# A change to a kernel

A Trainium2 kernel in Tile for eight cores. Each change is traced through the code before it is run; then its result is given, and at the end why.

## The inputs

From the reference program:

~~~python
kernel_name = 'mk_conv_attn_hybrid_d2_conv_nhwc96_acec33'
~~~

The reference program's inputs, by name, type and shape, before any split over the cores:

~~~text
x: bfloat16 [8, 64, 64, 96]
L0_conv_in_proj_w: bfloat16 [384, 96]
L0_conv_conv_w: bfloat16 [192, 1, 3, 3]
L0_conv_conv_b: bfloat16 [192]
L0_conv_x_proj_w: bfloat16 [4, 38, 192]
L0_conv_dt_proj_w: bfloat16 [4, 192, 6]
L0_conv_dt_proj_b: bfloat16 [4, 192]
L0_conv_A_logs: bfloat16 [768, 16]
L0_conv_Ds: bfloat16 [768]
L0_conv_ln_g: bfloat16 [192]
L0_conv_ln_b: bfloat16 [192]
L0_conv_out_proj_w: bfloat16 [96, 192]
L1_attn_Wqkv: bfloat16 [96, 288]
L1_attn_bqkv: bfloat16 [288]
L1_attn_Wff: bfloat16 [96, 96]
L1_attn_bff: bfloat16 [96]
L1_ffn_W1: bfloat16 [384, 96]
L1_ffn_b1: bfloat16 [384]
L1_ffn_W2: bfloat16 [96, 384]
L1_ffn_b2: bfloat16 [96]
~~~

## The kernel

This version passes the check below. Parts that the changes do not touch are left out, as marked.

~~~python
import concourse.bass as bass
from concourse import mybir
from concourse.masks import make_identity
BF = mybir.dt.bfloat16
F16 = mybir.dt.float16
F32 = mybir.dt.float32
U16 = mybir.dt.uint16
ACT = mybir.ActivationFunctionType
OP = mybir.AluOpType
AX = mybir.AxisListType
PSUM = bass.MemoryType.PSUM
DRAM = bass.MemoryType.DRAM
L = 4096
HL = 2048
D = 192
def input_shard_spec():
    return {"x": (("core_a", "core_b", "hbm"), None, None, None)}
def bc(ap, shape):
    return ap.to_broadcast(shape)
def kernel(tc, ins, outs):
    nc = tc.nc
    x_d = ins["x"][0].rearrange("h w c -> (h w) c")
    out_d = outs[0]
    from contextlib import ExitStack
    with ExitStack() as top:
        cst = top.enter_context(tc.tile_pool(name="cst", bufs=1))
        drm = top.enter_context(tc.tile_pool(name="drm", bufs=1, space=DRAM))
        main_stack = top.enter_context(ExitStack())
        identf = cst.tile([128, 128], F32, name="identf")
        make_identity(nc, identf[:])
        ident = cst.tile([128, 128], BF, name="ident")
        nc.vector.tensor_copy(ident[:], identf[:])
        sel = cst.tile([128, 16, 8, 16], BF, name="sel")
        nc.gpsimd.tensor_copy(
            sel[:], bc(ident[:].rearrange("p (g j) -> p g j", g=16).unsqueeze(3), [128, 16, 8, 16]))
        self_f = cst.tile([128, 8], F32, name="self_f")
        nc.vector.tensor_reduce(self_f[:], identf[:].rearrange("p (j n) -> p j n", n=16), axis=AX.X, op=OP.add)
        selY = cst.tile([128, 8], BF, name="selY")
        nc.vector.tensor_copy(selY[:], self_f[:])
        eighth = cst.tile([128, 128], BF, name="eighth")
        nc.vector.memset(eighth[:], 0.125)
        mhalf = cst.tile([128, 32], F32, name="mhalf")
        nc.vector.memset(mhalf[:], -0.5)
        acol = cst.tile([128, 96], F32, name="acol")
        dtb = cst.tile([128, 6], F32, name="dtb")
        wbcA = cst.tile([128, 4, 256], BF, name="wbcA")
        wbcB = cst.tile([128, 2, 256], BF, name="wbcB")
        wdA = cst.tile([128, 4, 128], BF, name="wdA")
        wdB = cst.tile([128, 2, 128], BF, name="wdB")
        wdA2 = cst.tile([128, 2, 128], BF, name="wdA2")
        wdB2 = cst.tile([128, 128], BF, name="wdB2")
        diagA = cst.tile([128, 128], BF, name="diagA")
        diagB = cst.tile([128, 64], BF, name="diagB")
        def quant(v):
            u = v.bitcast(U16)
            nc.vector.tensor_scalar(out=u, in0=u, scalar1=3221225472.0, scalar2=3221225472.0, op0=OP.add,
                                    op1=OP.subtract)
        idh = cst.tile([128, 128], F16, name="idh")
        nc.gpsimd.tensor_copy(idh[:], identf[:])
        wo1 = cst.tile([128, 96], BF, name="wo1")
        wo2 = cst.tile([64, 96], BF, name="wo2")
        lgf = cst.tile([128, 4], F32, name="lgf")
        wq = cst.tile([97, 288], BF, name="wq")
        wff = cst.tile([96, 96], BF, name="wff")
        bff = cst.tile([1, 96], BF, name="bff")
        wqTb = cst.tile([96, 97], BF, name="wqTb")
        maskb = cst.tile([96, 96], BF, name="maskb")
        w1T = cst.tile([96, 384], F16, name="w1T")
        w2T = cst.tile([128, 3, 96], F16, name="w2T")
        b1q = cst.tile([128, 3], F32, name="b1q")
        b2q = cst.tile([128, 96], F16, name="b2q")
        wzT = cst.tile([96, 192], BF, name="wzT")
        y13D = drm.tile([L, D], BF, name="y13D")
        xnD = drm.tile([96, L], BF, name="xnD")
        duD = [[drm.tile([128, L], BF, name=f"duD{p}{t}") for t in range(3)] for p in range(2)]
        big = main_stack.enter_context(tc.tile_pool(name="big", bufs=1))
        X13A = big.tile([128, 2, HL], BF, name="X13A", tag="xb0")
        X13B = big.tile([128, 2, HL], BF, name="X13B", tag="xb1")
        X02A = big.tile([128, 2, HL], BF, name="X02A")
        X02B = big.tile([128, 2, HL], BF, name="X02B")
        with tc.tile_pool(name="pro", bufs=1) as pro, tc.tile_pool(name="pps", bufs=1, space=PSUM) as pps:
            xl = pro.tile([128, 4, 8, 96], BF, name="xl")
# ... lines 83 to 85 left out
            winA = pro.tile([128, 96], BF, name="winA")
            winB = pro.tile([128, 96], BF, name="winB")
            wz1 = pro.tile([128, 96], BF, name="wz1")
            wz2 = pro.tile([64, 96], BF, name="wz2")
# ... lines 90 to 96 left out
            cwA = pro.tile([128, 9], BF, name="cwA")
            cwB = pro.tile([128, 9], BF, name="cwB")
# ... lines 99 to 102 left out
            cb16 = pro.tile([128, 2], BF, name="cb16")
# ... lines 104 to 106 left out
            cbf = pro.tile([128, 2], F32, name="cbf")
            nc.vector.tensor_copy(cbf[:], cb16[:])
            def prep_tail_weights():
                wo = pro.tile([96, D], BF, name="wo")
                nc.gpsimd.dma_start(out=wo[:], in_=ins["L0_conv_out_proj_w"][:, :])
                lgb = pro.tile([128, 4], BF, name="lgb")
# ... lines 113 to 118 left out
                for a, n, w in ((0, 128, wo1), (128, 64, wo2)):
                    p = pps.tile([128, 96], BF, name="wtp", tag="tp", bufs=2)
# ... lines 121 to 126 left out
                qtp = pps.tile([96, 97], BF, name="qtp", tag="tp", bufs=2)
                nc.tensor.transpose(qtp[:], wq[:, 0:96], ident[0:97, 0:97])
                nc.vector.tensor_copy(wqTb[:], qtp[:])
                e6 = pro.tile([6, 6, 16], F32, name="e6")
                nc.vector.tensor_copy(e6[:], bc(identf[0:6, 0:6].unsqueeze(2), [6, 6, 16]))
                mkp = pps.tile([96, 96], F32, name="mkp", tag="tp", bufs=2)
# ... lines 133 to 135 left out
                w1 = pro.tile([128, 3, 96], BF, name="w1")
                nc.gpsimd.dma_start(out=w1[:], in_=ins["L1_ffn_W1"].rearrange("(a p) c -> p a c", p=128))
                w2 = pro.tile([96, 384], BF, name="w2")
                nc.gpsimd.dma_start(out=w2[:], in_=ins["L1_ffn_W2"][:, :])
                b1 = pro.tile([128, 3], BF, name="b1")
                nc.gpsimd.dma_start(out=b1[:], in_=ins["L1_ffn_b1"].rearrange("(a p) -> p a", p=128))
                b2 = pro.tile([128, 96], BF, name="b2")
                nc.gpsimd.dma_start(out=b2[:], in_=ins["L1_ffn_b2"].rearrange("(o d) -> o d", o=1).to_broadcast([128, 96]))
                b1h = pro.tile([128, 3], F16, name="b1h")
# ... lines 145 to 149 left out
                for a in range(3):
                    p = pps.tile([96, 128], BF, name="w1p", tag="tp", bufs=2)
                    nc.tensor.transpose(p[:], w1[:, a, :], ident[:])
                    nc.vector.tensor_copy(w1T[:, 128 * a:128 * a + 128], p[:])
                    p = pps.tile([128, 96], BF, name="w2p", tag="tp", bufs=2)
# ... lines 155 to 158 left out
            xp = pro.tile([96, 66, 66], BF, name="xp")
# ... lines 160 to 162 left out
            for q in range(4):
                for jg in range(2):
                    tp = pps.tile([96, 4, 128], BF, name="tp", tag="tp", bufs=2)
                    for j in range(4):
                        nc.tensor.transpose(tp[:, j, :], xl[:, q, 4 * jg + j, :], ident[:])
                    for j in range(4):
                        eng = nc.vector.tensor_copy if j % 2 else nc.scalar.copy
                        eng(xpv[:, q, 4 * jg + j], tp[:, j, :].rearrange("c (h w) -> c h w", w=8))
            st = pro.tile([96, 8, 6], F32, name="st")
            for i in range(8):
                nc.vector.bn_stats(st[:, i, :], xp[:, 1 + 8 * i:9 + 8 * i, 1:65])
            mv = pro.tile([96, 2], F32, name="mv")
            nc.vector.bn_aggr(mv[:], st[:].rearrange("p a b -> p (a b)"))
            ms = pro.tile([96, 2], F32, name="ms")
# ... lines 177 to 179 left out
            e3 = pro.tile([32, 32, 3], F32, name="e3")
            nc.vector.tensor_copy(e3[:], bc(identf[0:32, 0:32].unsqueeze(2), [32, 32, 3]))
            gmp = pps.tile([96, 96], F32, name="gmp", tag="tp", bufs=2)
            e3f = e3[:].rearrange("p a b -> p (a b)")
            nc.tensor.matmul(gmp[:], e3f, e3f, start=True, stop=True)
            gm = pro.tile([96, 96], F32, name="gm")
            nc.vector.tensor_copy(gm[:], gmp[:])
            gsp = pps.tile([96, 2], F32, name="gsp", tag="tp", bufs=2)
            nc.tensor.matmul(gsp[:], gm[:], ms[:], start=True, stop=True)
            gs = pro.tile([96, 2], F32, name="gs")
            nc.vector.tensor_scalar(out=gs[:], in0=gsp[:], scalar1=1.0 / 3.0, scalar2=None, op0=OP.mult)
            gv = pro.tile([96, 4], F32, name="gv")
            nc.vector.tensor_tensor(out=gv[:, 0:1], in0=gs[:, 0:1], in1=gs[:, 0:1], op=OP.mult)
            nc.vector.tensor_tensor(out=gv[:, 1:2], in0=gs[:, 1:2], in1=gv[:, 0:1], op=OP.subtract)
            nc.vector.tensor_scalar(out=gv[:, 1:2], in0=gv[:, 1:2], scalar1=0.0, scalar2=None, op0=OP.max)
            nc.vector.tensor_scalar(out=gv[:, 1:2], in0=gv[:, 1:2], scalar1=1e-5, scalar2=None, op0=OP.add)
            nc.gpsimd.tensor_tensor(out=gv[:, 2:3], in0=gv[:, 1:2], in1=mhalf[0:96, 0:1], op=OP.pow)
            nc.vector.tensor_scalar(out=xp[:, 1:65, 1:65], in0=xp[:, 1:65, 1:65], scalar1=gs[:, 0:1],
                                    scalar2=gv[:, 2:3], op0=OP.subtract, op1=OP.mult)
            wt = pro.tile([96, 18, 128], BF, name="wt")
            for t, (w_, c_) in enumerate(((winA, cwA), (winB, cwB))):
                sc = pro.tile([128, 9, 96], BF, name="sc", tag="sc", bufs=2)
                nc.vector.tensor_tensor(out=sc[:], in0=bc(w_[:].unsqueeze(1), [128, 9, 96]),
                                        in1=bc(c_[:].unsqueeze(2), [128, 9, 96]), op=OP.mult)
                for q in range(3):
                    wp = pps.tile([96, 3, 128], BF, name="wp", tag="tp", bufs=2)
                    for i in range(3):
                        nc.tensor.transpose(wp[:, i, :], sc[:, 3 * q + i, :], ident[:])
                    nc.vector.tensor_copy(wt[:, 9 * t + 3 * q:9 * t + 3 * q + 3, :], wp[:])
            zp = pps.tile([96, 192], BF, name="zp", tag="tp", bufs=2)
# ... lines 210 to 212 left out
            xn = pro.tile([96, 4, 8, 128], BF, name="xn")
# ... lines 214 to 217 left out
            def prep_scalars():
                al = pro.tile([96, 128], BF, name="al")
                nc.sync.dma_start(out=al[:], in_=ins["L0_conv_A_logs"].rearrange("(q j) n -> q (j n)", j=8))
                alp = pps.tile([128, 96], BF, name="alp", tag="tp", bufs=2)
                nc.tensor.transpose(alp[:], al[:], ident[0:96, 0:96])
                nc.scalar.activation(acol[:], alp[:], ACT.Exp)
                nc.vector.tensor_scalar(out=acol[:], in0=acol[:], scalar1=-1.0, scalar2=None, op0=OP.mult)
                db = ins["L0_conv_dt_proj_b"].rearrange("k d -> d k")
                dt16 = pro.tile([128, 6], BF, name="dt16")
# ... lines 227 to 232 left out
                ds16 = pro.tile([128, 8], BF, name="ds16")
# ... lines 234 to 236 left out
                dsum = pro.tile([128, 2], F32, name="dsum")
# ... lines 238 to 240 left out
            def prep_proj():
                rbc = pro.tile([38, 2, 8, 16], BF, name="rbc")
# ... lines 243 to 245 left out
                rd = pro.tile([38, 4, 192], BF, name="rd")
                nc.gpsimd.memset(rd[:], 0.0)
                dtl = pro.tile([128, 4, 6], BF, name="dtl")
                dtl2 = pro.tile([64, 4, 6], BF, name="dtl2")
# ... lines 250 to 252 left out
                for k in range(4):
                    dp = pps.tile([6, 192], BF, name="dp", tag="tp", bufs=2)
# ... lines 255 to 257 left out
                xpw = pro.tile([38, 4, 256], BF, name="xpw")
# ... lines 259 to 262 left out
                for k in range(4):
                    ph, hi = (0, k // 2) if k % 2 == 1 else (1, k // 2)
                    for t in range(2):
                        wx = pps.tile([128, 448], F32, name="wx", tag="cv", bufs=4)
# ... lines 267 to 278 left out
            for hb in range(8):
# ... lines 280 to 284 left out
                for t, (xo, xs) in enumerate(((X02A, X13A), (X02B, X13B))):
                    cp = pps.tile([128, 512], F32, name="cp", tag="cv", bufs=4)
# ... lines 287 to 298 left out
        wk = ws.enter_context(tc.tile_pool(name="wk", bufs=1, reuse_waits="tile"))
        mps = ws.enter_context(tc.tile_pool(name="mps", bufs=1, space=PSUM, reuse_waits="tile"))
        KS = ((1, 3), (0, 2))
        state = [dict(B=[None, None], C=[None, None], D=[None] * 3, T=[None, None]) for _ in range(2)]
        XS = ((X13A, X13B), (X02A, X02B))
        SLOT = {(0, "B", 0): "B0", (0, "B", 1): "B1", (0, "C", 0): "C0", (0, "C", 1): "C1",
# ... lines 305 to 308 left out
        def flat(t):
            return t[:].rearrange("p e i -> p (e i)")
        def array(ph, kind, i):
            if state[ph][kind][i] is None:
                state[ph][kind][i] = big.tile([128, L], BF, name=f"{kind}{ph}{i}", tag=SLOT[ph, kind, i])
            return state[ph][kind][i]
        def xpart(ph):
            r = slice(64 * ph, 64 * ph + 64)
            return r, flat(XS[ph][0]), flat(XS[ph][1])
        def task_bc(ph, kind, i, e, hh, eng="act"):
            k, j = KS[ph][i], "BC".index(kind)
            r, XAf, XBf = xpart(ph)
            dst = array(ph, kind, i)
            c0 = HL * e + 1024 * hh
            rp = mps.tile([128, 1024], F32, name="rp", tag="rep", bufs=2)
            for c in range(2):
                s = slice(c0 + 512 * c, c0 + 512 * c + 512)
                o = rp[:, 512 * c:512 * c + 512]
                nc.tensor.matmul(o, wbcA[:, k, 128 * j:128 * j + 128], XAf[:, s], start=True, stop=False)
                nc.tensor.matmul(o, wbcB[r, k // 2, 128 * j:128 * j + 128], XBf[r, s], start=False, stop=True)
            if eng == "act":
                nc.scalar.copy(dst[:, c0:c0 + 1024], rp[:])
            else:
                nc.vector.tensor_copy(dst[:, c0:c0 + 1024], rp[:])
        def task_d(ph, t, e, hh, eng):
            r, XAf, XBf = xpart(ph)
            dl = array(ph, "D", t)
            if t < 2:
                k = KS[ph][t]
                w1, w2, bcol = wdA[:, k, :], wdB[r, k // 2, :], k
            else:
                w1, w2, bcol = wdA2[:, ph, :], wdB2[r, :], 4 + ph
            c0 = HL * e + 1024 * hh
            s = slice(c0, c0 + 1024)
            hold = []
            def one():
                rp = mps.tile([128, 1024], F32, name="rp", tag="rep", bufs=2)
                for c in range(2):
                    q = slice(c0 + 512 * c, c0 + 512 * c + 512)
                    o = rp[:, 512 * c:512 * c + 512]
                    nc.tensor.matmul(o, w1, XAf[:, q], start=True, stop=False)
                    nc.tensor.matmul(o, w2, XBf[r, q], start=False, stop=True)
                nc.scalar.activation(dl[:, s], rp[:], ACT.Softplus, bias=dtb[:, bcol:bcol + 1])
            def two():
                du = wk.tile([128, 1024], BF, name="dut", tag="tmp", bufs=2)
                eng.tensor_tensor(out=du[:], in0=dl[:, s], in1=(XAf if t < 2 else XBf)[:, s], op=OP.mult)
                hold.append(du)
            def three():
                nc.sync.dma_start(out=duD[ph][t][:, 2048 * hh + 1024 * e:2048 * hh + 1024 * e + 1024], in_=hold[0][:])
            return one, two, three
        def task_t(ph, which, e, c, eng):
            t = e if which == 0 else 2
            s = slice(HL * e + 512 * c, HL * e + 512 * c + 512)
            hold = []
            def one():
                tmp = wk.tile([128, 2, 512], BF, name="tt", tag="tmp", bufs=2)
                p0 = 2048 * (c // 2) + 1024 * e + 512 * (c % 2)
                nc.sync.dma_start(out=tmp[:, 0, :], in_=duD[ph][t][:, p0:p0 + 512])
                eng.tensor_tensor(out=tmp[:, 1, :], in0=state[ph]["B"][e][:, s], in1=state[ph]["C"][e][:, s], op=OP.mult)
                hold.append(tmp)
            def two():
                tmp = hold[0]
                dst = array(ph, "T", which)
                ps = mps.tile([128, 1024], F32, name="rp", tag="rep", bufs=2)
                nc.tensor.matmul(ps[:, 0:512], eighth[:], tmp[:, 1, :], start=True, stop=True)
                nc.vector.tensor_tensor(out=dst[:, s], in0=ps[:, 0:512], in1=tmp[:, 0, :], op=OP.mult)
            return one, two
        ysbs = [big.tile([128, 32, D], BF, name="ysb13", tag="ysb"), None]
# ... lines 377 to 386 left out
        N = len(halves)
        NP = N // 2
        def rep_exp(u, es, dst):
            lhs, sc, Dv, o = u["rep"]
            rp = mps.tile([128, 1024], F32, name="rp", tag="rep", bufs=2)
            for c in range(2):
                for q, e in enumerate(es):
                    nc.tensor.matmul(rp[:, 512 * c:512 * c + 512], lhs, Dv[:, e, o + 512 * c:o + 512 * c + 512],
                                     start=(q == 0), stop=(q == len(es) - 1))
            nc.scalar.activation(dst[:], rp[:], ACT.Exp, scale=sc)
        def stage_a(h):
            u = halves[h]
            ph, g, d, hh = u["ph"], u["g"], u["d"], u["hh"]
            S = state[ph]
            k = KS[ph][d]
            t = d if g < 16 else 2
            r = g if g < 16 else (g - 16) + 8 * d
            o = 1024 * hh
            du = wk.tile([128, 2, 1024], BF, name="du", tag="du", bufs=3)
            nc.sync.dma_start(out=du[:].rearrange("p e i -> p (e i)"),
                              in_=bc(duD[ph][t][8 * r:8 * r + 8, 2 * o:2 * o + 2048].unsqueeze(1), [8, 16, 2048]))
            b = wk.tile([128, 2, 1024], BF, name="b", tag="b", bufs=3)
            Bv = S["B"][d][:].rearrange("p (e i) -> p e i", e=2)
            (nc.vector if h < 2 else nc.gpsimd).tensor_tensor(out=b[:], in0=du[:], in1=Bv[:, :, o:o + 1024], op=OP.mult)
            u["rep"] = (sel[:, r].rearrange("p j n -> p (j n)"), acol[:, k * 24 + g:k * 24 + g + 1],
                        S["D"][t][:].rearrange("p (e i) -> p e i", e=2), o)
            as_ = wk.tile([128, 1024], BF, name="as_", tag="as", bufs=2)
            P = wk.tile([128, 1024], BF, name="P", tag="P", bufs=4)
            rep_exp(u, (1 - d,), as_)
            rep_exp(u, (0, 1), P)
            u.update(b=b, as_=as_, P=P)
        def stage_a2(h):
            u = halves[h]
            u["af"] = wk.tile([128, 1024], BF, name="af", tag="af", bufs=4)
            rep_exp(u, (u["d"],), u["af"])
        def stage_m2(h):
            u = halves[h]
            m2 = wk.tile([128, 1024], BF, name="m2", tag="m2", bufs=2)
            nc.vector.tensor_tensor(out=m2[:], in0=u["as_"][:], in1=u["b"][:, u["d"]], op=OP.mult)
            u["m2"] = m2
        def stage_s(h):
            u = halves[h]
            sp = mps.tile([128, 1024], F32, name="sp", tag="sp", bufs=1)
            for c in range(2):
                q = slice(512 * c, 512 * c + 512)
                nc.tensor.matmul(sp[:, q], ident[:], u["b"][:, 1 - u["d"], q], start=True, stop=False)
                nc.tensor.matmul(sp[:, q], ident[:], u["m2"][:, q], start=False, stop=True)
            u["sp"] = sp
        def stage_scan(h):
            u = halves[h]
            d, o = u["d"], 1024 * u["hh"]
            s = 1 - d
            if u["n"] == 0:
                X = wk.tile([128, 2, HL + 2], BF, name="X", tag="X", bufs=2)
                z = 0 if d == 0 else HL
                nc.vector.memset(X[:, s, z:z + 1], 0.0)
            else:
                X = halves[h - 1]["X"]
            u["X"] = X
            P, sp = u["P"], u["sp"]
            xo = X[:, s, 1 - d + o:1 - d + o + 1024]
            if d == 0:
                init = 0.0 if u["n"] == 0 else X[:, s, o:o + 1]
                nc.vector.tensor_tensor_scan(xo, P[:], sp[:], init, OP.mult, OP.add)
            else:
                init = 0.0 if u["n"] == 0 else X[:, s, o + 1024:o + 1025]
                nc.vector.tensor_tensor_scan(xo[:, ::-1], P[:, ::-1], sp[:, ::-1], init, OP.mult, OP.add)
        cur = {}
        def stage_c(h):
            u = halves[h]
            d, X, o, off = u["d"], u["X"], 1024 * u["hh"], 1 - u["d"]
            f, s = d, 1 - d
            nc.vector.tensor_tensor(out=X[:, f, off + o:off + o + 1024], in0=u["af"][:],
                                    in1=X[:, s, 1 - off + o:1 - off + o + 1024], op=OP.mult)
            hC = wk.tile([128, 2, 1024], BF, name="hC", tag="hC", bufs=2)
            Cv = state[u["ph"]]["C"][d][:].rearrange("p (e i) -> p e i", e=2)
            nc.vector.tensor_tensor(out=hC[:], in0=X[:, :, off + o:off + o + 1024], in1=Cv[:, :, o:o + 1024], op=OP.mult)
            u["hC"] = hC
        def rows(o, q, r):
            a = o + 512 * q + r
            return slice(a, a + 509, 4)
        def stage_y(h):
            u = halves[h]
            ph, g, d, hh, hC = u["ph"], u["g"], u["d"], u["hh"], u["hC"]
            S = state[ph]
            gi = g % 2
            if gi == 0 and d == 0 and u["n"] == 0:
                cur["yps"] = mps.tile([128, 2, 32, 8], F32, name="yps", tag="yps", bufs=2)
# ... lines 475 to 488 left out
            T = S["T"]
# ... lines 490 to 506 left out
            if last:
# ... lines 508 to 512 left out
                if ph == 1 and g == 1:
                    ysbs[1] = big.tile([128, 32, D], BF, name="ysb02", tag="ysb")
# ... lines 515 to 518 left out
        def load_y13(i, q):
            if q == 0:
                y13h[i] = big.tile([128, 16, D], BF, name=f"y13h{i}", tag=("C1", "Dl2")[i])
            yv = y13D[:].rearrange("(w j q h) d -> w q h j d", w=8, j=8, q=4)
            for w in range(8):
                nc.sync.dma_start(out=y13h[i][w:w + 121:8, 8 * q:8 * q + 8, :], in_=yv[w, 2 * i + q])
        def task_z(q):
            hold = []
            def one():
                if q == 0:
                    zT[0] = big.tile([128, L], BF, name="zTA", tag="Dl0")
                    zT[1] = big.tile([64, L], BF, name="zTB", tag="Dl1")
                xc = wk.tile([96, 1024], BF, name="xc", tag="tmp", bufs=2)
                nc.sync.dma_start(out=xc[:], in_=xnD[:, 1024 * q:1024 * q + 1024])
                hold.append(xc)
            def two():
                for zt, a, n in ((zT[0], 0, 128), (zT[1], 128, 64)):
                    rp = mps.tile([128, 1024], F32, name="rp", tag="rep", bufs=2)
                    for c in range(2):
                        nc.tensor.matmul(rp[0:n, 512 * c:512 * c + 512], wzT[:, a:a + n],
                                         hold[0][:, 512 * c:512 * c + 512], start=True, stop=True)
                    nc.scalar.activation(zt[:, 1024 * q:1024 * q + 1024], rp[0:n, :], ACT.Silu)
            return one, two
        def load_x():
            late["x"] = big.tile([128, 4, 768], BF, name="xres", tag="B0")
            nc.sync.dma_start(out=late["x"][:], in_=x_d.rearrange("(q p j) c -> p q (j c)", q=4, p=128))
        plan = {}
        def at(h, *fns):
            plan.setdefault(h, []).extend(fns)
        def pt(fn, *a):
            return lambda: fn(*a)
        def staged(h, gaps, fns):
            for fn, gap in zip(fns, gaps):
                plan.setdefault(h + gap, []).insert(0, fn) if gap else at(h, fn)
        order = ((0, 0), (1, 0), (0, 1), (1, 1))
        rorder = ((0, 1), (1, 1), (0, 0), (1, 0))
        pool, dve = nc.gpsimd, nc.vector
        for e, hh in order[:2]:
            for fn in task_d(0, 0, e, hh, dve):
                fn()
        for e, hh in order[:2]:
            task_bc(0, "B", 0, e, hh, "dve")
        for e, hh in order[2:]:
            at(-3, *task_d(0, 0, e, hh, dve))
        for e, hh in order[2:]:
            at(-3, pt(task_bc, 0, "B", 0, e, hh, "dve"))
        for e, hh in order[:2]:
            at(-2, pt(task_bc, 0, "C", 0, e, hh, "dve"))
        for e, hh in order[2:]:
            at(-1, pt(task_bc, 0, "C", 0, e, hh, "dve"))
        for i, (e, hh) in enumerate(rorder):
            h0 = -1 + i // 2
            at(h0, *task_d(0, 1, e, hh, dve))
            at(h0, pt(task_bc, 0, "B", 1, e, hh, "dve" if i < 2 else "act"))
            at(2 + i // 2, pt(task_bc, 0, "C", 1, e, hh))
            staged(1 + i, (0, 1), task_t(0, 0, 0, i, dve))
            staged(5 + i // 2, (0, 1), task_t(0, 0, 1, i, dve))
        for i, (e, hh) in enumerate(order):
            staged(12 + 3 * i, (0, 1, 2), task_d(0, 2, e, hh, pool))
        for i in range(8):
            staged(26 + i, (0, 2), task_t(0, 1, i // 4, i % 4, pool))
        for i, (e, hh) in enumerate(order):
            at(38 + 4 * i, pt(task_bc, 1, "B", 0, e, hh))
            at(40 + 4 * i, pt(task_bc, 1, "B", 1, e, hh))
            staged(65 + 3 * i, (0, 1, 2), task_d(1, 0, e, hh, pool))
            at(66 + 3 * i, pt(task_bc, 1, "C", 0, e, hh))
            staged(77 + 3 * i, (0, 1, 2), task_d(1, 1, *rorder[i], pool))
            at(NP - 3 + i, pt(task_bc, 1, "C", 1, *rorder[i]))
            staged(NP - 5 + i, (0, 2), task_t(1, 0, 0, i, pool))
            staged(NP + 2 + i, (0, 2), task_t(1, 0, 1, i, pool))
            at(NP + 1 + i, pt(load_y13, i // 2, i % 2))
            staged(NP + 12 + 3 * i, (0, 1, 2), task_d(1, 2, e, hh, pool))
            staged(NP + 68 + 4 * i, (0, 2), task_z(i))
        for i in range(8):
            staged(NP + 26 + 2 * i, (0, 2), task_t(1, 1, i // 4, i % 4, pool))
        at(NP + 67, load_x)
        ET = mybir.EngineType
        with tc.manual_schedule(engines={ET.PE, ET.Activation, ET.DVE, ET.Pool, ET.SP}):
            for h in range(-3, N + 1):
                if 0 <= h < N:
                    stage_scan(h)
                if h + 3 < N:
# ... lines 601 to 613 left out
        assert not plan
        ws.close()
        tl = top.enter_context(tc.tile_pool(name="tl", bufs=1, reuse_waits="tile"))
        tps = top.enter_context(tc.tile_pool(name="tps", bufs=1, space=PSUM, reuse_waits="tile"))
        J = 32
        y = ysbs[1]
        zTA, zTB, xres = zT[0], zT[1], late["x"]
        wqf = tl.tile([97, 288], F32, name="wqf")
        nc.gpsimd.tensor_copy(wqf[:], wq[:])
        wfff = tl.tile([96, 96], F32, name="wfff")
        nc.gpsimd.tensor_copy(wfff[:], wff[:])
        bfff = tl.tile([1, 96], F32, name="bfff")
        nc.gpsimd.tensor_copy(bfff[:], bff[:])
        wqT = tl.tile([96, 97], F32, name="wqT")
        nc.gpsimd.tensor_copy(wqT[:], wqTb[:])
        elast = tl.tile([1, 97], F32, name="elast")
        nc.gpsimd.memset(elast[:, 0:96], 0.0)
        nc.gpsimd.memset(elast[:, 96:97], 1.0)
        yn = tl.tile([128, J, D], BF, name="yn")
        t1h = [big.tile([128, 16, 96], F32, name=f"t1{i}", tag=("Dl2", "B1")[i]) for i in range(2)]
        def t1(j, n=4):
            return t1h[j // 16][:, j % 16:j % 16 + n, :]
        ygA = big.tile([128, J, 128], BF, name="ygA", tag="C0")
        ygB = big.tile([64, J, 128], BF, name="ygB", tag="C1")
        tn = big.tile([128, J, 98], F16, name="tn", tag="xb0")
        nc.gpsimd.memset(tn[:, :, 96:98], 1.0)
        tnT = big.tile([97, J, 128], F16, name="tnT", tag="xb1")
        x2 = big.tile([128, J, 96], F16, name="x2", tag="X02A")
        xqT = big.tile([96, J, 128], F16, name="xqT", tag="X02B")
        res = big.tile([128, 4, 768], BF, name="res", tag="T0")
        every = [tl.tile([128, 8, 768], BF, name=f"every{q}") for q in range(4)]
        class Norm:
            def __init__(self, nm, n, eps):
                self.n, self.eps = n, eps
                self.st = tl.tile([128, J, 6], F32, name=nm + "st", tag="lnst", bufs=2)
                self.mu, self.rs, self.nb, self.df = (tl.tile([128, J], F32, name=nm + s, tag="ln" + s, bufs=2)
                                                      for s in ("mu", "rs", "nb", "df"))
            def stats(self, src, q):
                st = self.st
                for j in range(8 * q, 8 * q + 8):
                    nc.vector.bn_stats(st[:, j, :], src(j))
                s = slice(8 * q, 8 * q + 8)
                mu, rs, nb, df = self.mu[:, s], self.rs[:, s], self.nb[:, s], self.df[:, s]
                nc.vector.tensor_tensor(out=df, in0=st[:, s, 1], in1=st[:, s, 4], op=OP.subtract)
                nc.vector.tensor_tensor(out=rs, in0=st[:, s, 2], in1=st[:, s, 5], op=OP.add)
                nc.vector.tensor_tensor(out=df, in0=df, in1=df, op=OP.mult)
                nc.vector.scalar_tensor_tensor(out=rs, in0=rs, scalar=4.0 / self.n, in1=df, op0=OP.mult, op1=OP.add)
                nc.vector.tensor_scalar(out=rs, in0=rs, scalar1=0.25, scalar2=self.eps, op0=OP.mult, op1=OP.add)
                nc.scalar.activation(rs, rs, ACT.Sqrt)
                nc.vector.tensor_tensor(out=mu, in0=st[:, s, 1], in1=st[:, s, 4], op=OP.add)
                nc.vector.tensor_scalar(out=mu, in0=mu, scalar1=0.5, scalar2=None, op0=OP.mult)
            def bias(self, q):
                s = slice(8 * q, 8 * q + 8)
                nc.vector.reciprocal(self.rs[:, s], self.rs[:, s])
                nc.vector.scalar_tensor_tensor(out=self.nb[:, s], in0=self.mu[:, s], scalar=-1.0, in1=self.rs[:, s],
                                               op0=OP.mult, op1=OP.mult)
            def apply(self, dst, src, j, act):
                if act:
                    nc.scalar.activation(dst, src, ACT.Identity, scale=self.rs[:, j:j + 1], bias=self.nb[:, j:j + 1])
                else:
                    nc.vector.tensor_scalar(out=dst, in0=src, scalar1=self.mu[:, j:j + 1], scalar2=self.rs[:, j:j + 1],
                                            op0=OP.subtract, op1=OP.mult)
        n0 = Norm("n0", 192.0, 1e-5)
        n1 = Norm("n1", 96.0, 1e-5)
        def gate(q):
            n0.bias(q)
            for j in range(8 * q, 8 * q + 8):
                n0.apply(yn[:, j, :], y[:, j, :], j, j % 2)
            for j4 in range(8 * q, 8 * q + 8, 4):
                pA = tps.tile([128, 4, 128], BF, name="pA", tag="tr", bufs=2)
                pB = tps.tile([64, 4, 128], BF, name="pB", tag="tr2", bufs=2)
                for j in range(4):
                    nc.tensor.transpose(pA[:, j, :], yn[:, j4 + j, 0:128], ident[:])
                    nc.tensor.transpose(pB[:, j, :], yn[:, j4 + j, 128:192], ident[:])
                s = slice(128 * j4, 128 * j4 + 512)
                for yg, p, zt, n, c in ((ygA, pA, zTA, 128, 0), (ygB, pB, zTB, 64, 1)):
                    v = yg[:, j4:j4 + 4, :].rearrange("p j l -> p (j l)")
                    nc.scalar.activation(v, p[:].rearrange("p j l -> p (j l)"), ACT.Identity, scale=lgf[0:n, c:c + 1],
                                         bias=lgf[0:n, 2 + c:3 + c])
                    nc.vector.tensor_tensor(out=v, in0=v, in1=zt[:, s], op=OP.mult)
                po = tps.tile([128, 4, 96], F32, name="po", tag="po", bufs=2)
                nc.tensor.matmul(po[:].rearrange("p j c -> p (j c)"), ident[:],
                                 xres[:, q, 96 * (j4 % 8):96 * (j4 % 8) + 384], start=True, stop=False,
                                 skip_group_check=True)
                for j in range(4):
                    nc.tensor.matmul(po[:, j, :], ygA[:, j4 + j, :], wo1[:], start=False, stop=False, skip_group_check=True)
                    nc.tensor.matmul(po[:, j, :], ygB[:, j4 + j, :], wo2[:], start=False, stop=j == 3,
                                     skip_group_check=True)
                nc.scalar.copy(t1(j4), po[:])
        gps = tps.tile([97, 97], F32, name="gps", tag="gps")
        def gram(q):
            n1.bias(q)
            for j in range(8 * q, 8 * q + 8):
                n1.apply(tn[:, j, 0:96], t1h[j // 16][:, j % 16, :], j, j % 2)
            for j4 in range(8 * q, 8 * q + 8, 4):
                pA = tps.tile([97, 4, 128], F16, name="pA2", tag="tr", bufs=2)
                for j in range(4):
                    nc.tensor.transpose(pA[:, j, :], tn[:, j4 + j, 0:97], idh[:])
                    nc.tensor.matmul(gps[:], tn[:, j4 + j, 0:97], tn[:, j4 + j, 0:97], start=(j4 + j == 0),
                                     stop=(j4 + j == J - 1))
                nc.scalar.copy(tnT[:, j4:j4 + 4, :], pA[:])
# ... lines 715 to 724 left out
        hqs = [big.tile([128, 3, 512], F16, name=f"hq{i}", tag=("T1", "B0")[i]) for i in range(2)]
        G = tl.tile([97, 97], F32, name="G")
        nc.vector.tensor_copy(G[:], gps[:])
        def small(lhsT, rhs, m, n, nm, mul=None, extra=None):
            p = tps.tile([m, n], F32, name=nm + "p", tag="po", bufs=2)
            nc.tensor.matmul(p[:], lhsT, rhs, start=True, stop=extra is None)
            if extra is not None:
                nc.tensor.matmul(p[:], extra[0], extra[1], start=False, stop=True)
            o = tl.tile([m, n], F32, name=nm)
            if mul is None:
                nc.vector.tensor_copy(o[:], p[:])
            else:
                nc.vector.tensor_tensor(out=o[:], in0=p[:], in1=mul, op=OP.mult)
            return o
        T2 = small(G[:], wqf[:, 96:192], 97, 96, "T2")
        KVT = small(wqf[:, 192:288], T2[:], 96, 96, "KVT", mul=maskb[:])
        M1 = small(KVT[:], wfff[:], 96, 96, "M1")
        Mf = small(wqT[:], M1[:], 97, 96, "Mf", extra=(elast[:], bfff[:]))
        M = tl.tile([97, 96], BF, name="M")
        Ml = tl.tile([97, 96], BF, name="Ml")
# ... lines 745 to 747 left out
        def attend(q):
            for j4 in range(8 * q, 8 * q + 8, 4):
                po = tps.tile([128, 4, 96], F32, name="po2", tag="po", bufs=2)
                for j in range(4):
                    nc.tensor.matmul(po[:, j, :], tnT[:, j4 + j, :], M[:], start=True, stop=False)
                    nc.tensor.matmul(po[:, j, :], tnT[:, j4 + j, :], Ml[:], start=False, stop=True)
                nc.vector.tensor_tensor(out=t1(j4), in0=po[:], in1=t1(j4), op=OP.add)
            n2.stats(t_of, q)
        def ffn(q):
            n2.bias(q)
            for j in range(8 * q, 8 * q + 8):
                n2.apply(x2[:, j, :], t1h[j // 16][:, j % 16, :], j, j % 2)
            quant(x2[:, 8 * q:8 * q + 8, :])
            for j4 in range(8 * q, 8 * q + 8, 4):
                pA = tps.tile([96, 4, 128], F16, name="pA3", tag="tr", bufs=2)
                for j in range(4):
                    nc.tensor.transpose(pA[:, j, :], x2[:, j4 + j, :], idh[:])
                nc.scalar.copy(xqT[:, j4:j4 + 4, :], pA[:])
                hq = hqs[j4 // 4 % 2]
                for a in range(3):
                    hp = tps.tile([128, 512], F32, name="hp", tag="tr2", bufs=2)
                    nc.tensor.matmul(hp[:], w1T[:, 128 * a:128 * a + 128],
                                     xqT[:, j4:j4 + 4, :].rearrange("p j l -> p (j l)"), start=True, stop=True)
                    nc.scalar.copy(hq[:, a, :], hp[:])
                    nc.vector.tensor_scalar(out=hq[:, a, :], in0=hq[:, a, :], scalar1=b1q[:, a:a + 1], scalar2=0.0,
                                            op0=OP.add, op1=OP.max)
                quant(hq[:])
                po = tps.tile([128, 4, 96], F32, name="po3", tag="po", bufs=2)
                for j in range(4):
                    for a in range(3):
                        nc.tensor.matmul(po[:, j, :], hq[:, a, 128 * j:128 * j + 128], w2T[:, a, :],
                                         start=(a == 0), stop=(a == 2))
                yh = tl.tile([128, 4, 96], F16, name="yh", tag="yh", bufs=2)
                nc.scalar.copy(yh[:], po[:])
                nc.gpsimd.tensor_tensor(out=yh[:], in0=yh[:], in1=bc(b2q[:].unsqueeze(1), [128, 4, 96]), op=OP.add)
                nc.vector.tensor_tensor(
                    out=res[:, q, 96 * (j4 % 8):96 * (j4 % 8) + 384].rearrange("p (j c) -> p j c", j=4),
                    in0=t1(j4), in1=yh[:], op=OP.add)
# ... lines 786 to 800 left out
~~~

## The check

Each version is built for the chip and then run in the instruction-level simulator with its race detector on. The run must end, and the outputs must be finite and agree with the reference within bounds. A version can fail by a data race, a semaphore race, a deadlock, NaN or inf, wrong values, a read of memory that it has not written, or a refusal by the build. The simulator fills memory that was never written with NaN and refuses most reads of bytes that still belong to an earlier tile. Tile gives a tile its slot at its first write; tiles of one tag take their slots in the order in which the code first writes them, while other ready work may be reordered; a deadlock over slots is found when the kernel is built. The race detector takes semaphore waits and drains, with what follows from them, as order. Queue order serves between TensorE's matmuls and transposes, except in the row-tile case below; on another engine it does not order a compute instruction's write after an earlier compute instruction's read, whatever the distance. It also counts as data races, when nothing orders them, two engines on one PSUM bank and 32-partition quadrant, reads included; two matmuls from different row tiles of one tiling mode into one bank and quadrant; and two Pool instructions in which different Q7 cores both read or both write the same 16 partitions, the cores being counted from each operand's start partition. A wait on an engine's compute instruction covers its earlier compute instructions. Most reads of SBUF or PSUM bytes last written under another tensor's name are refused, padding included.

## Change 1, to the kernel above

~~~diff
--- before.py
+++ after.py
@@ -42,6 +42,7 @@
         mhalf = cst.tile([128, 32], F32, name="mhalf")
         nc.vector.memset(mhalf[:], -0.5)
         acol = cst.tile([128, 96], F32, name="acol")
+        alog = cst.tile([128, 96], BF, name="alog")
         dtb = cst.tile([128, 6], F32, name="dtb")
         wbcA = cst.tile([128, 4, 256], BF, name="wbcA")
         wbcB = cst.tile([128, 2, 256], BF, name="wbcB")
@@ -79,6 +80,12 @@
         X02A = big.tile([128, 2, HL], BF, name="X02A")
         X02B = big.tile([128, 2, HL], BF, name="X02B")
         with tc.tile_pool(name="pro", bufs=1) as pro, tc.tile_pool(name="pps", bufs=1, space=PSUM) as pps:
+            wzero = pro.tile([128, 512], BF, name="wzero")
+            nc.vector.memset(wzero[:], 0.0)
+            def warm(n):
+                wp_ = pps.tile([128, 512], F32, name="warm", tag="cv", bufs=4)
+                for _ in range(n):
+                    nc.tensor.matmul(wp_[:], wzero[:, 0:128], wzero[:], start=True, stop=True)
             xl = pro.tile([128, 4, 8, 96], BF, name="xl")
             xv = x_d.rearrange("(q p j) c -> p q j c", q=4, p=128)
             for q in range(4):
@@ -156,6 +163,17 @@
                     nc.vector.tensor_copy(w2T[:, a, :], p[:])
                 quant(w1T[:])
                 quant(w2T[:])
+            warm(10)
+            wt = pro.tile([96, 18, 128], BF, name="wt")
+            for t, (w_, c_) in enumerate(((winA, cwA), (winB, cwB))):
+                sc = pro.tile([128, 9, 96], BF, name="sc", tag="sc", bufs=2)
+                nc.vector.tensor_tensor(out=sc[:], in0=bc(w_[:].unsqueeze(1), [128, 9, 96]),
+                                        in1=bc(c_[:].unsqueeze(2), [128, 9, 96]), op=OP.mult)
+                for q in range(3):
+                    wp = pps.tile([96, 3, 128], BF, name="wp", tag="tp", bufs=2)
+                    for i in range(3):
+                        nc.tensor.transpose(wp[:, i, :], sc[:, 3 * q + i, :], ident[:])
+                    nc.vector.tensor_copy(wt[:, 9 * t + 3 * q:9 * t + 3 * q + 3, :], wp[:])
             xp = pro.tile([96, 66, 66], BF, name="xp")
             nc.vector.memset(xp[:, 0:66:65, :], 0.0)
             nc.vector.memset(xp[:, 1:65, 0:66:65], 0.0)
@@ -165,9 +183,8 @@
                     tp = pps.tile([96, 4, 128], BF, name="tp", tag="tp", bufs=2)
                     for j in range(4):
                         nc.tensor.transpose(tp[:, j, :], xl[:, q, 4 * jg + j, :], ident[:])
-                    for j in range(4):
-                        eng = nc.vector.tensor_copy if j % 2 else nc.scalar.copy
-                        eng(xpv[:, q, 4 * jg + j], tp[:, j, :].rearrange("c (h w) -> c h w", w=8))
+                    nc.scalar.copy(xpv[:, q, 4 * jg:4 * jg + 4], tp[:].rearrange("c j (h w) -> c j h w", w=8))
+            warm(8)
             st = pro.tile([96, 8, 6], F32, name="st")
             for i in range(8):
                 nc.vector.bn_stats(st[:, i, :], xp[:, 1 + 8 * i:9 + 8 * i, 1:65])
@@ -188,6 +205,7 @@
             nc.tensor.matmul(gsp[:], gm[:], ms[:], start=True, stop=True)
             gs = pro.tile([96, 2], F32, name="gs")
             nc.vector.tensor_scalar(out=gs[:], in0=gsp[:], scalar1=1.0 / 3.0, scalar2=None, op0=OP.mult)
+            warm(8)
             gv = pro.tile([96, 4], F32, name="gv")
             nc.vector.tensor_tensor(out=gv[:, 0:1], in0=gs[:, 0:1], in1=gs[:, 0:1], op=OP.mult)
             nc.vector.tensor_tensor(out=gv[:, 1:2], in0=gs[:, 1:2], in1=gv[:, 0:1], op=OP.subtract)
@@ -196,16 +214,6 @@
             nc.gpsimd.tensor_tensor(out=gv[:, 2:3], in0=gv[:, 1:2], in1=mhalf[0:96, 0:1], op=OP.pow)
             nc.vector.tensor_scalar(out=xp[:, 1:65, 1:65], in0=xp[:, 1:65, 1:65], scalar1=gs[:, 0:1],
                                     scalar2=gv[:, 2:3], op0=OP.subtract, op1=OP.mult)
-            wt = pro.tile([96, 18, 128], BF, name="wt")
-            for t, (w_, c_) in enumerate(((winA, cwA), (winB, cwB))):
-                sc = pro.tile([128, 9, 96], BF, name="sc", tag="sc", bufs=2)
-                nc.vector.tensor_tensor(out=sc[:], in0=bc(w_[:].unsqueeze(1), [128, 9, 96]),
-                                        in1=bc(c_[:].unsqueeze(2), [128, 9, 96]), op=OP.mult)
-                for q in range(3):
-                    wp = pps.tile([96, 3, 128], BF, name="wp", tag="tp", bufs=2)
-                    for i in range(3):
-                        nc.tensor.transpose(wp[:, i, :], sc[:, 3 * q + i, :], ident[:])
-                    nc.vector.tensor_copy(wt[:, 9 * t + 3 * q:9 * t + 3 * q + 3, :], wp[:])
             zp = pps.tile([96, 192], BF, name="zp", tag="tp", bufs=2)
             nc.tensor.transpose(zp[:, 0:128], wz1[:], ident[:])
             nc.tensor.transpose(zp[:, 128:192], wz2[:], ident[0:64, 0:64])
@@ -220,8 +228,7 @@
                 nc.sync.dma_start(out=al[:], in_=ins["L0_conv_A_logs"].rearrange("(q j) n -> q (j n)", j=8))
                 alp = pps.tile([128, 96], BF, name="alp", tag="tp", bufs=2)
                 nc.tensor.transpose(alp[:], al[:], ident[0:96, 0:96])
-                nc.scalar.activation(acol[:], alp[:], ACT.Exp)
-                nc.vector.tensor_scalar(out=acol[:], in0=acol[:], scalar1=-1.0, scalar2=None, op0=OP.mult)
+                nc.vector.tensor_copy(alog[:], alp[:])
                 db = ins["L0_conv_dt_proj_b"].rearrange("k d -> d k")
                 dt16 = pro.tile([128, 6], BF, name="dt16")
                 nc.sync.dma_start(out=dt16[:, 0:4], in_=db[0:128, :])
@@ -298,6 +305,9 @@
         ws = top.enter_context(ExitStack())
         wk = ws.enter_context(tc.tile_pool(name="wk", bufs=1, reuse_waits="tile"))
         mps = ws.enter_context(tc.tile_pool(name="mps", bufs=1, space=PSUM, reuse_waits="tile"))
+        def prep_a():
+            nc.scalar.activation(acol[:], alog[:], ACT.Exp)
+            nc.vector.tensor_scalar(out=acol[:], in0=acol[:], scalar1=-1.0, scalar2=None, op0=OP.mult)
         KS = ((1, 3), (0, 2))
         state = [dict(B=[None, None], C=[None, None], D=[None] * 3, T=[None, None]) for _ in range(2)]
         XS = ((X13A, X13B), (X02A, X02B))
@@ -371,8 +381,12 @@
                 dst = array(ph, "T", which)
                 ps = mps.tile([128, 1024], F32, name="rp", tag="rep", bufs=2)
                 nc.tensor.matmul(ps[:, 0:512], eighth[:], tmp[:, 1, :], start=True, stop=True)
+                hold.extend((dst, ps))
+            def three():
+                tmp, dst, ps = hold
                 nc.vector.tensor_tensor(out=dst[:, s], in0=ps[:, 0:512], in1=tmp[:, 0, :], op=OP.mult)
-            return one, two
+            three.early = True
+            return one, two, three
         ysbs = [big.tile([128, 32, D], BF, name="ysb13", tag="ysb"), None]
         y13h = [None, None]
         zT = [None, None]
@@ -407,16 +421,16 @@
                               in_=bc(duD[ph][t][8 * r:8 * r + 8, 2 * o:2 * o + 2048].unsqueeze(1), [8, 16, 2048]))
             b = wk.tile([128, 2, 1024], BF, name="b", tag="b", bufs=3)
             Bv = S["B"][d][:].rearrange("p (e i) -> p e i", e=2)
-            (nc.vector if h < 2 else nc.gpsimd).tensor_tensor(out=b[:], in0=du[:], in1=Bv[:, :, o:o + 1024], op=OP.mult)
+            (nc.vector if h < 3 else nc.gpsimd).tensor_tensor(out=b[:], in0=du[:], in1=Bv[:, :, o:o + 1024], op=OP.mult)
             u["rep"] = (sel[:, r].rearrange("p j n -> p (j n)"), acol[:, k * 24 + g:k * 24 + g + 1],
                         S["D"][t][:].rearrange("p (e i) -> p e i", e=2), o)
             as_ = wk.tile([128, 1024], BF, name="as_", tag="as", bufs=2)
-            P = wk.tile([128, 1024], BF, name="P", tag="P", bufs=4)
             rep_exp(u, (1 - d,), as_)
-            rep_exp(u, (0, 1), P)
-            u.update(b=b, as_=as_, P=P)
+            u.update(b=b, as_=as_)
         def stage_a2(h):
             u = halves[h]
+            u["P"] = wk.tile([128, 1024], BF, name="P", tag="P", bufs=4)
+            rep_exp(u, (0, 1), u["P"])
             u["af"] = wk.tile([128, 1024], BF, name="af", tag="af", bufs=4)
             rep_exp(u, (u["d"],), u["af"])
         def stage_m2(h):
@@ -543,60 +557,69 @@
             late["x"] = big.tile([128, 4, 768], BF, name="xres", tag="B0")
             nc.sync.dma_start(out=late["x"][:], in_=x_d.rearrange("(q p j) c -> p q (j c)", q=4, p=128))
         plan = {}
+        early = {}
         def at(h, *fns):
             plan.setdefault(h, []).extend(fns)
         def pt(fn, *a):
             return lambda: fn(*a)
         def staged(h, gaps, fns):
             for fn, gap in zip(fns, gaps):
-                plan.setdefault(h + gap, []).insert(0, fn) if gap else at(h, fn)
+                if hasattr(fn, "early"):
+                    early.setdefault(h + gap, []).append(fn)
+                elif gap:
+                    plan.setdefault(h + gap, []).insert(0, fn)
+                else:
+                    at(h, fn)
         order = ((0, 0), (1, 0), (0, 1), (1, 1))
         rorder = ((0, 1), (1, 1), (0, 0), (1, 0))
         pool, dve = nc.gpsimd, nc.vector
+        def now(fns):
+            for fn in fns:
+                fn()
         for e, hh in order[:2]:
-            for fn in task_d(0, 0, e, hh, dve):
-                fn()
+            now(task_d(0, 0, e, hh, dve))
         for e, hh in order[:2]:
             task_bc(0, "B", 0, e, hh, "dve")
         for e, hh in order[2:]:
-            at(-3, *task_d(0, 0, e, hh, dve))
+            now(task_d(0, 0, e, hh, dve))
+        for e, hh in rorder:
+            now(task_d(0, 1, e, hh, dve))
         for e, hh in order[2:]:
-            at(-3, pt(task_bc, 0, "B", 0, e, hh, "dve"))
-        for e, hh in order[:2]:
-            at(-2, pt(task_bc, 0, "C", 0, e, hh, "dve"))
-        for e, hh in order[2:]:
-            at(-1, pt(task_bc, 0, "C", 0, e, hh, "dve"))
+            task_bc(0, "B", 0, e, hh, "dve")
+        prep_a()
+        for i, (e, hh) in enumerate(order):
+            at(-3 + i // 2, pt(task_bc, 0, "C", 0, e, hh, "dve"))
         for i, (e, hh) in enumerate(rorder):
-            h0 = -1 + i // 2
-            at(h0, *task_d(0, 1, e, hh, dve))
-            at(h0, pt(task_bc, 0, "B", 1, e, hh, "dve" if i < 2 else "act"))
+            at(-1 + i // 2, pt(task_bc, 0, "B", 1, e, hh, "dve" if i < 2 else "act"))
             at(2 + i // 2, pt(task_bc, 0, "C", 1, e, hh))
-            staged(1 + i, (0, 1), task_t(0, 0, 0, i, dve))
-            staged(5 + i // 2, (0, 1), task_t(0, 0, 1, i, dve))
+            staged(1 + i, (0, 1, 2), task_t(0, 0, 0, i, dve))
+            staged(5 + i // 2, (0, 1, 2), task_t(0, 0, 1, i, dve))
         for i, (e, hh) in enumerate(order):
             staged(12 + 3 * i, (0, 1, 2), task_d(0, 2, e, hh, pool))
         for i in range(8):
-            staged(26 + i, (0, 2), task_t(0, 1, i // 4, i % 4, pool))
+            staged(26 + 2 * i, (0, 2, 3), task_t(0, 1, i // 4, i % 4, pool))
         for i, (e, hh) in enumerate(order):
-            at(38 + 4 * i, pt(task_bc, 1, "B", 0, e, hh))
-            at(40 + 4 * i, pt(task_bc, 1, "B", 1, e, hh))
+            at(44 + 4 * i, pt(task_bc, 1, "B", 0, e, hh))
+            at(46 + 4 * i, pt(task_bc, 1, "B", 1, e, hh))
             staged(65 + 3 * i, (0, 1, 2), task_d(1, 0, e, hh, pool))
             at(66 + 3 * i, pt(task_bc, 1, "C", 0, e, hh))
             staged(77 + 3 * i, (0, 1, 2), task_d(1, 1, *rorder[i], pool))
             at(NP - 3 + i, pt(task_bc, 1, "C", 1, *rorder[i]))
-            staged(NP - 5 + i, (0, 2), task_t(1, 0, 0, i, pool))
-            staged(NP + 2 + i, (0, 2), task_t(1, 0, 1, i, pool))
+            staged(NP - 5 + i, (0, 2, 3), task_t(1, 0, 0, i, pool))
+            staged(NP + 1 + i, (0, 2, 3), task_t(1, 0, 1, i, pool))
             at(NP + 1 + i, pt(load_y13, i // 2, i % 2))
             staged(NP + 12 + 3 * i, (0, 1, 2), task_d(1, 2, e, hh, pool))
             staged(NP + 68 + 4 * i, (0, 2), task_z(i))
         for i in range(8):
-            staged(NP + 26 + 2 * i, (0, 2), task_t(1, 1, i // 4, i % 4, pool))
+            staged(NP + 26 + 2 * i, (0, 2, 3), task_t(1, 1, i // 4, i % 4, pool))
         at(NP + 67, load_x)
         ET = mybir.EngineType
         with tc.manual_schedule(engines={ET.PE, ET.Activation, ET.DVE, ET.Pool, ET.SP}):
             for h in range(-3, N + 1):
                 if 0 <= h < N:
                     stage_scan(h)
+                for fn in early.pop(h, ()):
+                    fn()
                 if h + 3 < N:
                     stage_a(h + 3)
                 if 0 <= h + 1 < N:
@@ -611,7 +634,7 @@
                     fn()
                 if 0 <= h + 2 < N:
                     stage_m2(h + 2)
-        assert not plan
+        assert not plan and not early
         ws.close()
         tl = top.enter_context(tc.tile_pool(name="tl", bufs=1, reuse_waits="tile"))
         tps = top.enter_context(tc.tile_pool(name="tps", bufs=1, space=PSUM, reuse_waits="tile"))
@@ -642,6 +665,10 @@
         xqT = big.tile([96, J, 128], F16, name="xqT", tag="X02B")
         res = big.tile([128, 4, 768], BF, name="res", tag="T0")
         every = [tl.tile([128, 8, 768], BF, name=f"every{q}") for q in range(4)]
+        def warm(n):
+            p = tps.tile([128, 512], F32, name="warm", tag="warm")
+            for _ in range(n):
+                nc.tensor.matmul(p[:], ident[:], zTA[:, 0:512], start=True, stop=True)
         class Norm:
             def __init__(self, nm, n, eps):
                 self.n, self.eps = n, eps
@@ -676,6 +703,7 @@
         n0 = Norm("n0", 192.0, 1e-5)
         n1 = Norm("n1", 96.0, 1e-5)
         def gate(q):
+            warm(8 if q == 0 else 3)
             n0.bias(q)
             for j in range(8 * q, 8 * q + 8):
                 n0.apply(yn[:, j, :], y[:, j, :], j, j % 2)
@@ -702,6 +730,7 @@
                 nc.scalar.copy(t1(j4), po[:])
         gps = tps.tile([97, 97], F32, name="gps", tag="gps")
         def gram(q):
+            warm(3)
             n1.bias(q)
             for j in range(8 * q, 8 * q + 8):
                 n1.apply(tn[:, j, 0:96], t1h[j // 16][:, j % 16, :], j, j % 2)
@@ -754,6 +783,7 @@
                 nc.vector.tensor_tensor(out=t1(j4), in0=po[:], in1=t1(j4), op=OP.add)
             n2.stats(t_of, q)
         def ffn(q):
+            warm(3)
             n2.bias(q)
             for j in range(8 * q, 8 * q + 8):
                 n2.apply(x2[:, j, :], t1h[j // 16][:, j % 16, :], j, j % 2)
@@ -769,8 +799,11 @@
                     nc.tensor.matmul(hp[:], w1T[:, 128 * a:128 * a + 128],
                                      xqT[:, j4:j4 + 4, :].rearrange("p j l -> p (j l)"), start=True, stop=True)
                     nc.scalar.copy(hq[:, a, :], hp[:])
-                    nc.vector.tensor_scalar(out=hq[:, a, :], in0=hq[:, a, :], scalar1=b1q[:, a:a + 1], scalar2=0.0,
-                                            op0=OP.add, op1=OP.max)
+                    if a == 1:
+                        nc.scalar.activation(hq[:, a, :], hq[:, a, :], ACT.Relu, bias=b1q[:, a:a + 1])
+                    else:
+                        nc.vector.tensor_scalar(out=hq[:, a, :], in0=hq[:, a, :], scalar1=b1q[:, a:a + 1], scalar2=0.0,
+                                                op0=OP.add, op1=OP.max)
                 quant(hq[:])
                 po = tps.tile([128, 4, 96], F32, name="po3", tag="po", bufs=2)
                 for j in range(4):
@@ -780,7 +813,7 @@
                 yh = tl.tile([128, 4, 96], F16, name="yh", tag="yh", bufs=2)
                 nc.scalar.copy(yh[:], po[:])
                 nc.gpsimd.tensor_tensor(out=yh[:], in0=yh[:], in1=bc(b2q[:].unsqueeze(1), [128, 4, 96]), op=OP.add)
-                nc.vector.tensor_tensor(
+                nc.gpsimd.tensor_tensor(
                     out=res[:, q, 96 * (j4 % 8):96 * (j4 % 8) + 384].rearrange("p (j c) -> p j c", j=4),
                     in0=t1(j4), in1=yh[:], op=OP.add)
         ov = out_d.rearrange("r h w c -> r (h w) c").rearrange("r (q p j) c -> q p r (j c)", q=4, p=128)
~~~

### Trace

1. The hunks in order.
   - `alog` is a new [128, 96] BF tile in `cst`.
   - `wzero` (1 KiB per partition) is a new tile in `pro`, and the prologue `warm` uses PSUM tag `cv`.
   - The `wt` block moves ahead of `xp`, using tags `sc` and `tp`.
   - One ACT copy replaces four copies out of each `tp`.
   - `prep_scalars` fills `alog`, and `prep_a` computes `acol` later.
   - `task_t` splits into one, two and three. Its `rep` and `tmp` tiles are held until three, which is marked early.
   - `P` moves from `stage_a` to `stage_a2`, and `b` for h = 2 moves to DVE.
   - The plan is rewritten, with `early` run just after `stage_scan`.
   - The tail gains `warm` (PSUM tag `warm`), an ACT Relu for a == 1, and a Pool add into `res`.

2. Prologue `warm` and `wt`. `wzero` is memset before use. `warm` writes a [128, 512] F32 tile, 2048 bytes, which is one bank as the Trainium skill requires of a matmul output. It takes a `cv` slot, so no bank is added. The moved `wt` block reads `winA`, `cwA`, `winB`, `cwB` and `ident`. The tiles are declared above it, and the loads fall among left-out lines near those declarations. This place is quiet.

3. The merged copy `nc.scalar.copy(xpv[:, q, 4 * jg:4 * jg + 4], ...)`. The source is c, j = 4, h = 16, w = 8 and the destination has the same counts, so there are three free dims after the partition. ACT may read PSUM. Closed.

4. `acol`. `alp` is BF and `alog` is BF, so the copy loses nothing. `prep_a()` runs before the manual block, and the first printed reader of `acol` is `rep_exp` in `stage_a(0)` at trip -3. The bytes are written in time.

5. `P` in `stage_a2`. Its readers are the scans. The call line of `stage_a2` is left out; it must precede the scan's read of `u["P"]`, and the printed lines do not settle it. Nothing is charged here.

6. `hold` in `task_t`. After one it is [tmp], and after two it is [tmp, dst, ps]; `tmp, dst, ps = hold` matches. The task_z call uses gaps (0, 2) with two functions, neither marked early. Indexing is sound.

7. The `rep` tag, bufs=2. Does holding `ps` into the next trip block PE for ever? Trip 2: plan[2] = [two_0, C1_0, C1_1, one_1]. `ps` takes one slot and C1_0 the other, so C1_1's matmul waits for three_0 at trip 3. C1_1 is copied out by ACT. DVE has one_1, `stage_m2(4)` and `stage_scan(3)` before three_0. one_1 reads B and C pieces already written, and `stage_m2(4)` uses `as_` of trip 1. No printed DVE work ahead of three_0 needs C1_1. This is a stall and not a cycle, as far as the printed lines show.

8. The `tmp` tag, also bufs=2: `name="tt", tag="tmp", bufs=2`. Each tt tile is first written in one, and last read in three by `in1=tmp[:, 0, :]`. Its slot comes back only after three. For `staged(1 + i, (0, 1, 2), task_t(0, 0, 0, i, dve))`:
   - ones are at trips 1, 2, 3, 4;
   - twos are at 2, 3, 4, 5;
   - threes are in early[3], early[4], early[5], early[6].

   For `staged(5 + i // 2, (0, 1, 2), task_t(0, 0, 1, i, dve))`:
   - ones are at 5, 5, 6, 6;
   - twos are at 6, 6, 7, 7;
   - threes are in early[7], early[7], early[8], early[8].

9. Slots by trip. The `dut` tiles of task_d are stored before the loop, so their slots return.
   - Trip 1: tt0.
   - Trip 2: tt0, tt1, full.
   - Trip 3: three_0 frees a slot, tt2 takes it.
   - Trip 4: three_1 frees a slot, tt3 takes it. Live are tt2 and tt3.
   - Trip 5: early runs three_2, so tt3 alone is live. plan[5] = [two_3, one'_0, one'_1], since two_3 is inserted at the front and the ones are appended. one'_0 takes the free slot. one'_1 needs a third, while tt3 waits for three_3 in early[6].

10. Is that wait satisfiable? The `eng` passed is `dve`, so one'_1 contains `eng.tensor_tensor(out=tmp[:, 1, :], ...)` on DVE at trip 5. three_3 is `nc.vector.tensor_tensor(out=dst[:, s], ...)`, also on DVE, at trip 6. The block is `tc.manual_schedule(engines={..., ET.DVE, ...})`, so DVE keeps the written order, and the Trainium skill gives that queue as strict FIFO. one'_1 waits for tt3's slot; that slot waits for three_3, which stands behind one'_1 on the same queue. The DMA of one'_1 on SP waits for the same slot and cannot help. The cycle is closed.

11. Could the older code have had the same count? There, two held the DVE read of tmp and stood at the front of plan[5], so tt3 was released before one'_0 and one'_1. The split moved that read past them. In the old form two tiles were enough; now three are live at once.

12. The later uses of `tmp`. At trip 26 + 2i the previous but one tile is freed at 29 + 2(i - 2) = 25 + 2i, so that run fits. At NP - 5 + i, one_2 is written in the trip of two_0 and waits for three_0 of the next trip, but its product is on Pool and three is on DVE. That is a stall like step 7. Trip 6 would repeat the DVE cycle: ones'_2 and '_3 stand before threes'_0 and '_1 of trip 7.

13. Tail. The printed tags `tr`, `tr2`, `po`, `gps` and `warm` take 2 + 2 + 2 + 1 + 1 = 8 banks, exactly the PSUM; left-out lines may hold others. `warm` reads `zTA`, written in task_z, and no printed tile retakes tag `Dl0`. The Relu bias `b1q` is F32 [128, 1]. The Pool add uses SBUF operands only.

14. Weighing. The `tmp` cycle at trip 5 does not depend on timing: two slots, three live tiles, and the releasing read behind the blocked write on one ordered queue. It should be found when slots are granted, at build, before any data is compared. The forecast is a deadlock.

Verdict before the run: it deadlocks (chance of passing: 4 in 100).

### Result

The version deadlocked.

~~~text
concourse.bass_interp.DeadlockException: Deadlock detected!
Tile tt_1305 (needed by I-1306, InstDMACopy from kernel.py::376) is waiting for a slot of tag 'tmp' of pool 'wk' (bufs=2); all of that tag's slots are held by tt_1248, tt_1302.
Tile sp_1323 (needed by I-1324, InstMatmult from kernel.py::446) is waiting for a slot of tag 'sp' (without tag= or offset=, a tile's tag is its name) of pool 'mps' (bufs=1); all of that tag's slots are held by sp_1264.
Tile as__1318 (needed by I-1322, InstActivation from kernel.py::410) is waiting for a slot of tag 'as' of pool 'wk' (bufs=2); all of that tag's slots are held by as__1205, as__1259.
If the tiles on a line above must be live at the same time, raise bufs= for their tag or give some of them another tag.
Core 0, ins I-1309, InstTensorTensor from kernel.py::439 deadlocked waiting for instruction I-1307, InstTensorTensor from kernel.py::377 to start in instruction I-1309
Core 0, ins I-1311, InstMemset from kernel.py::456 deadlocked waiting for instruction I-1309, InstTensorTensor from kernel.py::439 to start in instruction I-1311
Core 0, ins I-1312, InstTensorScalarPtr from kernel.py::467 deadlocked waiting for instruction I-1311, InstMemset from kernel.py::456 to start in instruction I-1312
Core 0, ins I-1313, InstTensorTensor from kernel.py::387 deadlocked waiting for instruction I-1312, InstTensorScalarPtr from kernel.py::467 to start in instruction I-1313
Core 0, ins I-1315, InstDMACopy from kernel.py::420 deadlocked waiting for instruction I-1306, InstDMACopy from kernel.py::376 to start in instruction I-1315
Core 0, ins I-1317, InstTensorTensor from kernel.py::424 deadlocked waiting for instruction I-1315, InstDMACopy from kernel.py::420 to complete in instruction I-1317
Core 0, ins I-1325, InstMatmult from kernel.py::447 deadlocked waiting for instruction I-1309, InstTensorTensor from kernel.py::439 to complete in instruction I-1325
[cut]
~~~

## Trying a fix

Steps 8 to 10 found this fault: `tt_1305` is the tile of one'_1, `tt_1248` and `tt_1302` are tt3 and the tile of one'_0, line 377 is the blocked product and line 387 the releasing read. Repair: these eight DVE tasks read `tmp` in the trip of their two.

~~~diff
--- before.py
+++ after.py
@@ -574,4 +574,7 @@
         rorder = ((0, 1), (1, 1), (0, 0), (1, 0))
         pool, dve = nc.gpsimd, nc.vector
+        def paired(fns):
+            one, two, three = fns
+            return one, lambda: now((two, three))
         def now(fns):
             for fn in fns:
@@ -593,6 +596,6 @@
             at(-1 + i // 2, pt(task_bc, 0, "B", 1, e, hh, "dve" if i < 2 else "act"))
             at(2 + i // 2, pt(task_bc, 0, "C", 1, e, hh))
-            staged(1 + i, (0, 1, 2), task_t(0, 0, 0, i, dve))
-            staged(5 + i // 2, (0, 1, 2), task_t(0, 0, 1, i, dve))
+            staged(1 + i, (0, 1), paired(task_t(0, 0, 0, i, dve)))
+            staged(5 + i // 2, (0, 1), paired(task_t(0, 0, 1, i, dve)))
         for i, (e, hh) in enumerate(order):
             staged(12 + 3 * i, (0, 1, 2), task_d(0, 2, e, hh, pool))
~~~

`plan[5]` then reads tt3 out before one'_0 and one'_1, and `plan[6]` empties both slots before the last two ones, so two slots suffice. No tile is added and T[0] is complete no later than in the change. The Pool runs near NP still wait for a three of the next trip, but on DVE, ahead of what their blocked product feeds. The remaining risk is a second fault in that run, in left-out call order, or in the tail's PSUM total of eight printed banks. Chance of passing: 77 in 100.

The patched version passed the check.

The run confirms that the cycle at trip 5 is gone and that no further fault stops the check; the patched version was not run on a chip. The patch cures the fault. It gives up the deferred `tmp` read for eight DVE tasks and keeps it for the Pool tasks. The first three tasks, with i = 0 to 2, were not themselves at fault, and no run tested the patch without them. No other printed place needs mending.

## Why change 1 failed

A slot returns only after its tile's last access, here the last read, and that read must not stand behind the blocked writer in one engine's written order. The rule comes from the `bufs=2` of the tag and from `manual_schedule`, and the message bears it out. Before the change, two held the DVE read and led trip 5, so the tile of trip 4 was released before the two new ones.

On a chip. The build stops while the instructions are being ordered, so no program exists and nothing reaches a chip.

The trace in hindsight. The forecast was right, and steps 8 to 10 decided it.

Step 7 is false in "C1_1's matmul waits for three_0 at trip 3". `ps` holds one `rep` slot, but the slot of C1_0 returns after its ACT copy and C1_1 can take it. Its conclusion that no cycle forms there is unharmed: the failing build got past trip 3.

Step 12's repeat at trip 6 was not run. In the patched version the reads of threes'_0 and '_1 lead `plan[6]`, ahead of ones'_2 and '_3. The Pool gaps near NP stand as the change wrote them and passed, which bears out that the wait step 12 found there closes no cycle.

Steps 2, 5, 7 and 13 rested partly on left-out lines. The patched version keeps the moved `wt`, the `P` move and the tail `warm`, so the doubts of steps 2, 5 and 13 close.

To carry over. When a staged task under a manual schedule is split so that a tile's last read moves to a later trip, recount the live tiles of its tag trip by trip against `bufs`, and check that the releasing read does not stand behind the blocked write, whether directly on the same engine or through work of other engines that waits for that write.
